# A change to a kernel

A Trainium2 kernel in raw Bass. Each change is traced through the code before it is run; then its result is given, and at the end why.

## The inputs

From the reference program:

~~~python
kernel_name = 'mk_conv_seq_d2_conv_nchw128_3ca195'
~~~

The reference program's inputs, by name, type and shape:

~~~text
x: float32 [32, 128, 56, 56]
L0_conv_dw_kernel: float32 [128, 1, 7, 7]
L0_conv_dw_bias: float32 [128]
L0_conv_ln_gamma: float32 [128]
L0_conv_ln_beta: float32 [128]
L0_conv_Wg: float32 [128, 8]
L0_conv_bg: float32 [8]
L0_conv_W1: float32 [8, 128, 512]
L0_conv_b1: float32 [8, 512]
L0_conv_W2: float32 [8, 512, 128]
L0_conv_b2: float32 [8, 128]
L0_conv_layer_scale: float32 [128, 1, 1]
L1_conv_w1: float32 [8, 128]
L1_conv_b1: float32 [8]
L1_conv_g1: float32 [8]
L1_conv_be1: float32 [8]
L1_conv_m1: float32 [8]
L1_conv_v1: float32 [8]
L1_conv_wh: float32 [128, 8]
L1_conv_bh: float32 [128]
L1_conv_ww: float32 [128, 8]
L1_conv_bw: float32 [128]
L1_conv_wc: float32 [128, 128, 3, 3]
L1_conv_bc: float32 [128]
L1_conv_g2: float32 [128]
L1_conv_be2: float32 [128]
L1_conv_m2: float32 [128]
L1_conv_v2: float32 [128]
~~~

## The kernel

This version passes the check below. Parts that the changes do not touch are left out, as marked.

~~~python
# ... lines 1 to 5 stand in the diff
BF16 = mybir.dt.bfloat16
U32 = mybir.dt.uint32
I32 = mybir.dt.int32
U16 = mybir.dt.uint16
ALU = mybir.AluOpType
ACT = mybir.ActivationFunctionType
AX_X = mybir.AxisListType.X
C = 128
# ... lines 14 to 19 left out
E = 8
NH = 4
KT = 49
CHK = 7
NCHK = KT // CHK
BLOCKS = 4
# ... lines 26 to 32 stand in the diff
POSITIONS_USED = 130
FIRST_BLOCK = 1 + CLASSES
LEAST_BLOCKS = FIRST_BLOCK + 784
ROWS = 128 * (LEAST_BLOCKS + CLASSES)
FIRST_PART = 13
def plan(n_images):
# ... lines 39 to 43 left out
    return dict(N=n_images, T=tokens, CAP=cap, PR=pairs, J=pairs * KT, LAST=blocks - (TILES - 1) * BLOCKS)
class Steps:
    def __init__(self, eng, sem, per_round):
        self.eng, self.sem, self.per_round, self.base, self.k = eng, sem, per_round, 0, 0
# ... lines 48 to 50 left out
    def done(self, ins):
        self.k += 1
        ins.then_inc(self.sem, 1)
        self.eng.wait_ge(self.sem, self.base + self.k)
def column(v):
    return v.rearrange("(c o) -> c o", o=1)
def row(v, partitions):
    return v.rearrange("(a c) -> a c", a=1).to_broadcast([partitions, v.shape[0]])
def set_identity(pool, ident, sem):
    pool.memset(ident, 0.0).then_inc(sem, 1)
    pool.wait_ge(sem, 1)
    pool.affine_select(out=ident, in_=ident, compare_op=ALU.not_equal, fill=1.0, base=0,
                       pattern=[[-1, 128]], channel_multiplier=1).then_inc(sem, 1)
def conv_norm_phase(nc, s, x, dw_kernel, dw_bias, bands, conv, xn, ln_gamma, ln_beta, Wg, bg, logits):
    N, PR = s["N"], s["PR"]
# ... lines 66 to 85 left out
    with ExitStack() as ctx:
        sb = lambda name, shape, dt=F32: ctx.enter_context(nc.sbuf_tensor(name, shape, dt))
        sem = lambda name: ctx.enter_context(nc.semaphore(name))
# ... lines 89 to 110 left out
        taps_in, bias_in, vec_in = sem("taps_in"), sem("bias_in"), sem("vec_in")
        band_set, band_out, margins_set = sem("band_set"), sem("band_out"), sem("margins_set")
        ident_set, ones_set, turner_set, sums_done, shift_set = map(
            sem, ("ident_set", "ones_set", "turner_set", "sums_done_n", "shift_set"))
# ... lines 115 to 133 left out
        def half_stored(eng, hf):
            for b in range(RB):
                eng.wait_ge(rows_out[b], 32 * (NPAIR // RB) * (hf + 1))
        @block.sync
        def _(sp):
            sp.dma_start(taps[:], dw_kernel.rearrange("c o kh kw -> c (o kh kw)").rearrange("c (kh kw) -> c kh kw", kh=KS)).then_inc(taps_in, 16)
            sp.dma_start(bias_all[:], row(dw_bias, 128)).then_inc(bias_in, 16)
# ... lines 141 to 201 left out
        def _(pool):
            pool.memset(turner[:, 0:C], -1.0 / C).then_inc(ident_set, 1)
            pool.wait_ge(ident_set, 1)
            pool.affine_select(out=turner[:, 0:C], in_=turner[:, 0:C], compare_op=ALU.not_equal, fill=1.0 - 1.0 / C, base=0,
                               pattern=[[-1, C]], channel_multiplier=1).then_inc(ident_set, 1)
# ... lines 207 to 251 left out
        def _(act):
            act.wait_ge(margins_set, 1)
            act.wait_ge(bias_in, 16)
# ... lines 255 to 303 left out
        def _(pe):
# ... lines 305 to 336 left out
            pe.wait_ge(ident_set, 2)
# ... lines 338 to 343 left out
                        pe.wait_ge(rows_ready, NPAIR)
                    chunk(i - LAG)
# ... lines 346 to 353 stand in the diff
        self.xn, self.xy, self.slots = xn, xy, slots
        self.chunks = s["PR"] * NCHK
        self.chunk = [sb(f"chunk{i}", [128, CHK, C]) for i in range(self.STAGED)]
        self.twice = [sb(f"twice{i}", [128, CHK, 2, C]) for i in range(self.DOUBLED)]
        self.chunk_in = [sem(f"chunk_in{i}") for i in range(self.STAGED)]
        self.copied = sem("copied")
        self.scattered = [sem(f"scattered{i}") for i in range(self.DOUBLED)]
        self.chunks_scattered = sem("chunks_scattered")
    def load(self, pool, n):
        g, ch = divmod(n, NCHK)
        i = n % self.STAGED
        pool.dma_start(self.chunk[i][:].rearrange("p k c -> p (k c)"),
                       self.xn[g * 128:(g + 1) * 128, ch * CHK * C:(ch + 1) * CHK * C]).then_inc(self.chunk_in[i], 16)
    def landed(self, pool, n):
        turn, i = divmod(n, self.DOUBLED)
        pool.wait_ge(self.scattered[i], (turn + 1) * CHK * 16)
        pool.sem_inc(self.chunks_scattered, 1)
    def put(self, pool, n, limit):
        i, d = n % self.STAGED, n % self.DOUBLED
        pool.wait_ge(self.chunk_in[i], (n // self.STAGED + 1) * 16)
        if n >= self.DOUBLED:
            pool.wait_ge(self.scattered[d], (n // self.DOUBLED) * CHK * 16)
        pool.tensor_copy(self.twice[d][:], self.chunk[i][:].unsqueeze(2).to_broadcast([128, CHK, 2, C])).then_inc(self.copied, 1)
        pool.wait_ge(self.copied, n + 1)
        if n + self.STAGED < self.chunks:
            self.load(pool, n + self.STAGED)
        for j in range(CHK):
            at = j * self.chunks + n
            pool.indirect_dma_start(
                out=self.xy[:, :], out_offset=bass.IndirectOffsetOnAxis(ap=self.slots[:, at:at + 1], axis=0),
# ... lines 384 to 387 left out
class Picks:
    def __init__(self, nc, ctx, s, gates):
        sb = lambda name, shape, dt=F32: ctx.enter_context(nc.sbuf_tensor(name, shape, dt))
# ... lines 391 to 396 stand in the diff
        self.where = sb("where", [128, POSITIONS, 2, E], U32)
# ... lines 398 to 404 stand in the diff
    EV = EG // 2
# ... lines 406 to 409 left out
    RANK_GROUPS = [(c, min(c + 5, ALL)) for c in range(0, ALL, 5)]
# ... lines 411 to 415 left out
    EDGE = E * MARKS
    assert MARKS * STEP == GR
    with ExitStack() as ctx:
        sb = lambda name, shape, dt=F32: ctx.enter_context(nc.sbuf_tensor(name, shape, dt))
        sem = lambda name: ctx.enter_context(nc.semaphore(name))
        area = sb("area", [128, 3 * E * J])
        prio = area[:, 0:E * J].rearrange("p (e j) -> p e j", e=E)
        temp = area[:, E * J:2 * E * J]
        late = area[:, 2 * E * J:3 * E * J].bitcast(BF16)
        pick = [late[:, c * E * J:(c + 1) * E * J].rearrange("p (e j) -> p e j", e=E) for c in (1, 0)]
# ... lines 426 to 437 stand in the diff
        code, code0 = (t[:].rearrange("p (k g) -> p k g", k=CHK) for t in (picks.code, picks.code0))
        slots_k = slots[:].rearrange("p (k g) -> p k g", k=CHK)
# ... lines 440 to 451 stand in the diff
        zeros = sb("zeros", [128, 2 * C])
# ... lines 453 to 462 left out
        fresh, done_by, shift = (spent[:, i * E * EDGE:(i + 1) * E * EDGE].rearrange("p (e i) -> p e i", e=E) for i in range(3))
        free = area[:, ALL * J // 2:]
# ... lines 465 to 469 left out
        tails_u = sb("tails_u", [128, CLASSES], U32)
# ... lines 471 to 474 left out
        total = ctx.enter_context(nc.psum_tensor("total", [128, GROUPS, 512], F32))
        lower = ctx.enter_context(nc.psum_tensor("lower", [128, 2, 512], F32))
        sums = ctx.enter_context(nc.psum_tensor("sums", [128, 2, 512], F32))
        extra = ctx.enter_context(nc.psum_tensor("extra", [128, 2, 512], F32))
        sum_bank = [sums[:, 0, :], sums[:, 1, :], lower[:, 0, :], lower[:, 1, :]]
        early_bank = total[:, 1, :]
        low_bank = [total[:, 0, :], extra[:, 0, :], extra[:, 1, :], sums[:, 0, :], sums[:, 1, :], lower[:, 0, :], lower[:, 1, :]]
        mid_ready, signs_ready, count_ready, total_ready = (
            [sem(f"{n}{h}") for h in range(GROUPS)] for n in ("mid_ready", "signs_ready", "count_ready", "total_ready"))
        consts_set, ramps_set, dve_step, exp_ask, exp_done, above_counted, above_total, zeros_set = map(
            sem, ("consts_set", "ramps_set", "dve_step", "exp_ask", "exp_done", "above_counted", "above_total", "zeros_set"))
        pool_step = sem("pool_step")
        ties_set, ties_summed, flags_set, class_summed, sums_copied, class_lower, placed = map(
# ... lines 488 to 493 stand in the diff
        def by_token(t):
            return t.unsqueeze(1).to_broadcast([128, E, J])
        def group(t, h):
# ... lines 497 to 513 stand in the diff
            sp.wait_ge(zeroed, 48 + 16 * CLASSES)
        @block.gpsimd
        def _(pool):
# ... lines 517 to 522 stand in the diff
                pool.memset(enough[:, h * EG + EV:(h + 1) * EG], float(2 * CAP - 128 * J))
            pool.memset(cand[:], 0.5)
# ... lines 525 to 530 left out
            limit = pool.to_reg(ROWS - 1)
            for n in range(scatter.STAGED):
                scatter.load(pool, n)
# ... lines 534 to 558 left out
            pool.wait_ge(zeroed, 48 + 16 * CLASSES)
# ... lines 560 to 563 left out
        def _(act):
            act.wait_ge(exp_ask, 1)
            act.activation(top[1], top[1], ACT.Exp).then_inc(exp_done, 1)
            for r in range(SEARCH_STEPS):
                for h in range(GROUPS):
                    act.wait_ge(mid_ready[h], r + 1)
                    for i in range(EG - EV):
                        e = h * EG + EV + i
                        last = act.activation(junk[:, e, :], prio[:, e, :], ACT.Sign, bias=minus_mid[:, e:e + 1],
                                              accum_out=count[:, e:e + 1])
                    last.then_inc(signs_ready[h], 1)
            act.wait_ge(ramps_set, 1)
            for i, (c0, c1) in enumerate(SUM_GROUPS):
                act.wait_ge(class_summed, 1 + i)
                for c in range(c0, c1):
                    last = act.activation(run[:, c, 1:GR + 1], sum_bank[i % 4][:, (c - c0) * GR:(c - c0 + 1) * GR], ACT.Copy,
# ... lines 580 to 582 left out
            act.wait_ge(zeroed, 48)
            clear_tails(act, CLASSES // 2, CLASSES)
            act.wait_ge(table_set, 1)
            act.dma_start(tables.where[0:1, 0:128, :, :], where_rows[:, 0, :, :]).then_inc(table_out, 16)
            act.dma_start(tables.where[0:1, 128:POSITIONS, :, :], where_rows[0:REST, 1, :, :]).then_inc(table_out, 16)
            act.dma_start(chunks_row[0:1, 0:128, :], chunks_f[:, 0, :]).then_inc(table_out, 16)
            act.dma_start(chunks_row[0:1, 128:POSITIONS, :], chunks_f[0:REST, 1, :]).then_inc(table_out, 16)
# ... lines 590 to 595 stand in the diff
                    pe.wait_ge(count_ready[h], r + 1)
                    pe.wait_ge(signs_ready[h], r + 1)
                    pe.matmul(total[:, h, 0:EG], ones[:], group(count, h), start=True, stop=True).then_inc(total_ready[h], 1)
            pe.wait_ge(above_counted, 1)
            pe.matmul(total[:, 0, 0:E], ones[:], count[:], start=True, stop=True).then_inc(above_total, 1)
            pe.wait_ge(ramps_set, 1)
            pe.wait_ge(ties_set, 1)
            for out, by in ((sums, ones_b), (lower, below_b)):
                for h in range(2):
                    for k in range(CHK):
                        last = pe.matmul(out[:, h, 0:EG * GR], by[:], tie[:, h * EG:(h + 1) * EG, k, :],
                                         start=(k == 0), stop=(k == CHK - 1))
            last.then_inc(ties_summed, 1)
            for i, (c0, c1) in enumerate(SUM_GROUPS):
# ... lines 610 to 619 left out
            def class_ranks(i):
                c0, c1 = RANK_GROUPS[i]
# ... lines 622 to 633 left out
        def _(dve):
            own = Steps(dve, dve_step, 10 ** 6)
            do = own.done
            def fold(out, of, op, temp, n, parts=1):
# ... lines 638 to 641 left out
                do(last)
                do(dve.tensor_tensor(quarter, half[:, 0:2, :], half[:, 2:4, :], op))
# ... lines 644 to 667 stand in the diff
                        dve.wait_ge(total_ready[h], r)
                        do(dve.tensor_tensor(group(hit, h), total[:, h, 0:EG], group(enough, h), ALU.is_ge))
                        if r == 1:
                            do(dve.scalar_tensor_tensor(group(enough, h), group(hit, h), 4.0 * 128 * J, group(enough, h),
# ... lines 672 to 677 left out
                    for i in range(EV):
                        e = h * EG + i
                        last = dve.tensor_scalar(junk[:, e, :], prio[:, e, :], cand[:, e:e + 1], 0.0, ALU.is_ge, ALU.add,
                                                 accum_out=count[:, e:e + 1])
# ... lines 682 to 685 left out
            do(dve.scalar_tensor_tensor(bound[:], hit[:], 0.5 ** SEARCH_STEPS, low[:], ALU.mult, ALU.add))
            for e in range(E):
# ... lines 688 to 694 stand in the diff
            do(dve.memset(ahead[:, :, 0, :], 0.0))
            for e in range(E):
                last = dve.tensor_scalar(tie[:, e], prio_k[:, e], bound[:, e:e + 1], 2.0 ** e, ALU.is_equal, ALU.mult)
            last.then_inc(ties_set, 1)
            for e in range(E):
                last = dve.tensor_scalar(kept[:, e], prio_k[:, e], bound[:, e:e + 1], 2.0 ** e, ALU.is_gt, ALU.mult)
            do(last)
            dve.wait_ge(ties_set, 1)
            for k in range(1, CHK):
                do(dve.tensor_tensor(ahead[:, :, k], ahead[:, :, k - 1], tie[:, :, k - 1], ALU.add))
# ... lines 705 to 717 left out
            def bits(out, of, temp):
                do(dve.tensor_tensor(temp[:, 0:4], of[:, 0:4], of[:, 4:8], ALU.add))
                do(dve.tensor_tensor(temp[:, 4:6], temp[:, 0:2], temp[:, 2:4], ALU.add))
                do(dve.tensor_tensor(out, temp[:, 4], temp[:, 5], ALU.add))
# ... lines 722 to 727 left out
            def place_classes(bank, before, c0, c1, g0, g1):
                G = g1 - g0
                ranks = bank[:, 0:(c1 - c0) * G].rearrange("p (c g) -> p c g", g=G)
                do(dve.tensor_tensor(ranks, ranks, before, ALU.add))
                for c in range(c0, c1):
                    do(dve.copy_predicated(place[:, :, g0:g1], flags[:, c, :, g0:g1].bitcast(U16),
                                           ranks[:, c - c0, :].unsqueeze(1).to_broadcast([128, CHK, G])))
                dve.sem_inc(placed, 1)
            def rank_within(g0, g1):
                for d in range(1, CHK):
                    out = inner[:, 1:, g0:g1] if d == 1 else same[:, 0:CHK - d, g0:g1]
                    do(dve.tensor_tensor(out, code[:, d:, g0:g1], code[:, 0:CHK - d, g0:g1], ALU.is_equal))
# ... lines 740 to 742 left out
                do(dve.tensor_tensor(slots_k[:, :, g0:g1], place[:, :, g0:g1], inner[:, :, g0:g1], ALU.add))
            def whole_part(t):
# ... lines 745 to 752 stand in the diff
            do(dve.tensor_copy(block_in[:, 1:], blocks_c[:]))
            do(dve.tensor_tensor_scan(block_in[:], one_c[:], block_in[:], 0.0, ALU.mult, ALU.add))
# ... lines 755 to 760 left out
            dve.tensor_scalar(tails_u[0:1, :], tail_block[0:1, :], 128.0, None, ALU.mult).then_inc(tails_set, 1)
# ... lines 762 to 766 left out
            dve.wait_ge(class_lower, 1)
            place_classes(early_bank, early_run[:, :, 0:G0], 0, ALL, 0, G0)
# ... lines 769 to 774 stand in the diff
            whole_part(marks[:, :, 1:MARKS])
            do(dve.tensor_tensor(marks[:, :, MARKS], block_at, blocks_c[:], ALU.add))
# ... lines 777 to 783 left out
            do(dve.tensor_tensor(fresh, seen[:, :, E:], seen[:, :, 0:EDGE], ALU.subtract))
            do(dve.tensor_tensor_scan(flat(done_by), flat(edge_on[:]), flat(fresh), 0.0, ALU.mult, ALU.add))
# ... lines 786 to 788 left out
            do(dve.tensor_tensor(flat(fresh)[:, 0:last_i], flat(shift)[:, 1:], flat(shift)[:, 0:last_i], ALU.subtract))
            for h in range(2):
                do(dve.tensor_scalar(rank[:, h, :], done_by[:, :, EDGE - 1], rank_base[:, h:h + 1], None, ALU.add))
            for h in range(2):
                for e in range(E):
                    at = rank[:, h, e:e + 1]
# ... lines 795 to 800 left out
            do(dve.tensor_tensor(address[:], address[:], origin[:].unsqueeze(1).to_broadcast([128, 2, E]), ALU.add))
# ... lines 802 to 808 left out
            do(dve.tensor_tensor(used[:], used[:], dump[:].unsqueeze(1).to_broadcast([128, 2, E]), ALU.mult))
            dve.tensor_tensor(where_rows[:, :, 1, :], address[:], used[:], ALU.add).then_inc(table_set, 1)
            for i, (c0, c1) in enumerate(RANK_GROUPS):
                dve.wait_ge(class_lower, 2 + i)
                place_classes(low_bank[i % len(low_bank)], run[:, c0:c1, G0:GR], c0, c1, G0, GR)
            dve.wait_ge(placed, 1 + NRG)
            set_slots(G0, GR)
# ... lines 816 to 822 stand in the diff
    RING = E
    AHEAD = 5
    chunks_scattered = scatter.chunks_scattered
    with ExitStack() as ctx:
        sb = lambda name, shape, dt=F32: ctx.enter_context(nc.sbuf_tensor(name, shape, dt))
        sem = lambda name: ctx.enter_context(nc.semaphore(name))
        halves = xy.rearrange("r (h c) -> (r h) c", h=2)
# ... lines 830 to 840 stand in the diff
        hid = [sb(f"hid{h}", [128, NH, NT]) for h in range(2)]
        yt = [sb(f"yt{h}", [C, NT]) for h in range(2)]
        xt_ps = [ctx.enter_context(nc.psum_tensor(f"xt_ps{h}", [128, 512], F32)) for h in range(2)]
# ... lines 844 to 851 stand in the diff
        hid_done, hid_ready = sem("hid_done"), sem("hid_ready")
        y_done, yt_ready = sem("y_done"), sem("yt_ready")
        back_done, out_ready = sem("back_done"), sem("out_ready")
        block = ctx.enter_context(nc.Block())
        def rounds(eng, turn):
            for e in range(E):
                turn(e, e, 0, True, False, False)
            with eng.Fori(1, TILES - 2) as q:
# ... lines 860 to 863 left out
            for e in range(E):
# ... lines 865 to 885 stand in the diff
                return [sp.snap(r, donate=True, min_val=0, max_val=2 * ROWS - 256 + 1) for r in regs]
            def load(t, e, q, fresh, blocks):
                i = e % RING
                if not fresh:
                    sp.wait_ge(turned, t - RING + 1)
                at = addresses(q, e, 0, blocks)
                sp.wait_ge(chunks_scattered, sp.value_load(tables.chunks[0:1, bass.ds(q, 1), e:e + 1].rearrange("p q e -> p (q e)"),
                                                           min_val=1, max_val=PR * NCHK))
                for k in range(blocks):
                    sp.dma_start(rows_in[i][:, k, :], halves[bass.ds(at[k], 256), :].rearrange("(p h) c -> p h c", h=2)[:, 0, :]
                                 ).then_inc(tile_in[i], 16)
            def store(t, e, q, blocks):
                i = e % RING
                sp.wait_ge(out_ready, t + 1)
                at = addresses(q, e, 1, blocks)
                for k in range(blocks):
                    sp.dma_start(halves[bass.ds(at[k], 256), :].rearrange("(p h) c -> p h c", h=2)[:, 0, :], rows_out[i][:, k, :]
# ... lines 903 to 905 left out
            def turn(t, e, q, first, last, before_last):
                if not (last and e + AHEAD >= E):
                    wraps = e + AHEAD >= E
                    load(t + AHEAD, (e + AHEAD) % E, q + wraps, first and not wraps,
# ... lines 910 to 912 left out
            for i in range(RING):
# ... lines 914 to 930 stand in the diff
                    pe.wait_ge(xt_ready, t - 1)
                for k in range(blocks):
                    last = pe.transpose(xt_ps[e % 2][:, k * 128:(k + 1) * 128], rows_in[e][:, k, :], ident[:])
                last.then_inc(turned, 1)
            def up(t, e, fresh, cols):
                pe.wait_ge(xt_ready, t + 1)
                for f in range(NH):
                    if not fresh:
                        pe.wait_ge(hid_ready, t * NH + f - NH + 1)
# ... lines 940 to 946 stand in the diff
                    last = pe.matmul(y_ps[:, 0:cols], w2_sb[e][:, f, :], hid[e % 2][:, f, 0:cols],
                                     start=(f == 0), stop=(f == NH - 1))
                last.then_inc(y_done, 1)
            def columns_to_rows(t, e, fresh, blocks):
                pe.wait_ge(yt_ready, t + 1)
                if not fresh:
                    pe.wait_ge(out_ready, t)
                for k in range(blocks):
                    last = pe.transpose(back_ps[:, k, :], yt[e % 2][:, k * 128:(k + 1) * 128], ident[:])
                last.then_inc(back_done, 1)
            rows_to_columns(0, 0, 0, True, BLOCKS)
            def turn(t, e, q, first, last, before_last):
                blocks = LAST if last else BLOCKS
                wraps = e + 1 == E
                up(t, e, first and e == 0, blocks * 128)
                if not (last and wraps):
                    rows_to_columns(t + 1, (e + 1) % E, q + wraps, first and e == 0,
                                    LAST if last or before_last and wraps else BLOCKS)
                if not (first and e < 1):
                    down(t - 1, (e - 1) % E, first and e == 1, (blocks if e >= 1 else BLOCKS) * 128)
                if not (first and e < 2):
                    columns_to_rows(t - 2, (e - 2) % E, first and e == 2, blocks if e >= 2 else BLOCKS)
# ... lines 969 to 971 left out
            columns_to_rows(end - 2, E - 2, False, LAST)
# ... lines 973 to 979 stand in the diff
                    if f == 0 and not (first and e < 2):
                        act.wait_ge(y_done, t - 1)
                    act.wait_ge(hid_done, t * NH + f + 1)
                    act.activation(hid[e % 2][:, f, 0:cols], hid_ps[f][:, 0:cols], ACT.Gelu,
                                   bias=b1_cols[:, e * NH + f:e * NH + f + 1]).then_inc(hid_ready, 1)
# ... lines 985 to 997 stand in the diff
                    dve.wait_ge(hid_done, t * NH - NH)
                dve.tensor_copy(xt[e % 2][:, 0:cols], xt_ps[e % 2][:, 0:cols]).then_inc(xt_ready, 1)
            def scale(t, e, fresh, cols):
                dve.wait_ge(y_done, t + 1)
                if not fresh:
                    dve.wait_ge(back_done, t - 1)
                dve.tensor_scalar(yt[e % 2][:, 0:cols], y_ps[:, 0:cols], b2_cols[:, e:e + 1], scale_col[:, 0:1],
                                  ALU.add, ALU.mult).then_inc(yt_ready, 1)
            def result(t, e, q, fresh, blocks):
                dve.wait_ge(back_done, t + 1)
                if not fresh:
                    dve.wait_ge(tile_out[e], q * (16 * BLOCKS))
                dve.tensor_copy(rows_out[e][:, 0:blocks, :], back_ps[:, 0:blocks, :]).then_inc(out_ready, 1)
            def split_gates():
                own = Steps(dve, gate_step, 10 ** 6)
                do = own.done
                code, code0 = picks.code, picks.code0
# ... lines 1015 to 1042 left out
def output_phase(nc, s, x, xn, xy, ln_beta, slots, gates, logits, out, p):
    PR, N = s["PR"], s["N"]
# ... lines 1045 to 1056 left out
    with ExitStack() as ctx:
        sb = lambda name, shape, dt=F32: ctx.enter_context(nc.sbuf_tensor(name, shape, dt))
        sem = lambda name: ctx.enter_context(nc.semaphore(name))
        ident = sb("ident_o", [128, 128])
# ... lines 1061 to 1087 left out
        ident_set, const_in, eps_set, const_turned, const_copied, const_step, root_ask, root_done, const_ready, margins_set, zero_set = map(
# ... lines 1089 to 1096 left out
        dve_step = sem("dve_o_step")
# ... lines 1098 to 1110 left out
        def _(sp):
# ... lines 1112 to 1114 left out
            for group in (vec, small):
                for n, dst in group.items():
                    sp.dma_start(dst[:], column(p[n])).then_inc(const_in, 16)
            def load_z(g, ch, first):
                if not first:
                    sp.wait_ge(tp_done, (g - 1) * NCHK + ch + 1)
                sp.dma_start(z[ch], xn[bass.ds(g * 128, 128), ch * CC:(ch + 1) * CC]).then_inc(xn_in[ch], 16)
            def load_x(g, b):
                sp.dma_start(summed[b][:].rearrange("c (n q) -> c n q", n=2),
                             x_v[:, bass.ds(g * 2, 2), :]).then_inc(x_in[b], 16)
# ... lines 1125 to 1138 left out
        def _(pool):
# ... lines 1140 to 1144 left out
            def set_index(n, slot):
                pool.tensor_tensor(index[slot][:], slots[:].rearrange("p (k g) -> p k g", k=CHK)[:, :, n],
                                   zero[:].to_broadcast([128, CHK]), ALU.add).then_inc(index_set, 1)
# ... lines 1148 to 1170 left out
        def _(pe):
            pe.wait_ge(ident_set, 2)
            pe.wait_ge(const_in, 17 * 16)
            wc_v = wc_rows.rearrange("o (c t) -> o t c", t=9)
            for t in range(9):
                if t >= 1:
                    pe.wait_ge(const_copied, t)
                pe.transpose(cpre[:, 0:C], wc_v[:, t, :], ident[:]).then_inc(const_turned, 1)
# ... lines 1179 to 1181 left out
            pe.transpose(cpre[0:RED, 256:384], ww_rows[:], ident[:]).then_inc(const_turned, 1)
# ... lines 1183 to 1196 left out
            def body(g, b, first, last_pair, first_prev=False):
# ... lines 1198 to 1203 left out
                for ch in range(NCHK):
# ... lines 1205 to 1214 left out
                    if ch in LAST_CHUNK:
                        bank(img, i)
                        bank(img, i + 1)
                        at = g * 2 + img
                        pe.wait_ge(pooled_ready, at + 1)
                        pe.matmul(ap[0:RED, 0:A], w1_t[:], pooled[:], start=True, stop=True).then_inc(att1_done, 1)
                        bank(img, i + 2)
                        pe.wait_ge(att_ready, at + 1)
# ... lines 1223 to 1239 left out
        def _(act):
# ... lines 1241 to 1245 left out
            def conv_out(g, b, i, fresh):
# ... lines 1247 to 1254 left out
                act.dma_start(out_v[:, bass.ds(g * 2 + img, 1), hb * HB * W:(hb + 1) * HB * W],
                              outb[o][:].unsqueeze(1)).then_inc(out_done[o], 16)
            def weights(at):
                act.wait_ge(att2_done, at + 1)
# ... lines 1259 to 1286 left out
        def _(dve):
# ... lines 1288 to 1300 left out
            own = Steps(dve, const_step, 10 ** 6)
# ... lines 1302 to 1308 left out
            do(dve.tensor_tensor(shift1[:], small["b1"][:], small["m1"][:], ALU.subtract))
# ... lines 1310 to 1333 left out
            def attend(g, b, img, last):
                at = g * 2 + img
# ... lines 1336 to 1346 left out
                dve.wait_ge(att1_done, at + 1)
# ... lines 1348 to 1353 left out
                dve.wait_ge(weigh_ready, at + 1)
# ... lines 1355 to 1358 left out
                dve.wait_ge(half_scaled, at + 1)
# ... lines 1360 to 1369 left out
def build(nc, x, dw_kernel, dw_bias, ln_gamma, ln_beta, Wg, bg, W1, b1, W2, b2, layer_scale,
          w1, ab1, g1, be1, m1, v1, wh, bh, ww, bw, wc, bc, g2, be2, m2, v2, out):
    s = plan(x.shape[0])
    bands = nc.dram_tensor("bands", (C * KS, 2 * H), F32).ap()
    conv = nc.dram_tensor("conv", (2, C, H, s["N"] // 2 * W), F32).ap()
    xy = nc.dram_tensor("xy", (ROWS + 1, 2 * C), F32).ap()
    xn = nc.dram_tensor("xn", (s["PR"] * 128, KT * C), F32).ap()
    with ExitStack() as ctx:
        logits = ctx.enter_context(nc.sbuf_tensor("logits", [128, E, s["J"]], F32))
        conv_norm_phase(nc, s, x, dw_kernel, dw_bias, bands, conv, xn, ln_gamma, ln_beta, Wg, bg, logits)
# ... lines 1380 to 1389 stand in the diff
_INS = ["x"] + ["L0_conv_" + n for n in ("dw_kernel", "dw_bias", "ln_gamma", "ln_beta", "Wg", "bg", "W1", "b1", "W2", "b2", "layer_scale")] \
    + ["L1_conv_" + n for n in ("w1", "b1", "g1", "be1", "m1", "v1", "wh", "bh", "ww", "bw", "wc", "bc", "g2", "be2", "m2", "v2")]
def kernel(**inputs):
    import numpy as _np
    import concourse.bacc as _bacc
    from concourse import mybir as _mybir
    from concourse.bass_utils import run_bass_kernel_spmd as _run
    nc = _bacc.Bacc("TRN2", target_bir_lowering=False, num_devices=1)
    arrays, args = {}, []
    for name in _INS:
        a = _np.ascontiguousarray(inputs[name])
        arrays[f"in_{name}_dram"] = a
        args.append(nc.dram_tensor(f"in_{name}_dram", a.shape, _mybir.dt.from_np(a.dtype), kind="ExternalInput").ap())
    shape = inputs["x"].shape
    args.append(nc.dram_tensor("out_dram", shape, _mybir.dt.float32, kind="ExternalOutput").ap())
# ... lines 1405 to 1407 left out
~~~

## The check

Each version is built for the chip and then run in the instruction-level simulator with its race detector on. The run must end, and the outputs must be finite and agree with the reference within bounds. A version can fail by a data race, a semaphore race, a deadlock, NaN or inf, wrong values, a read of memory that it has not written, or a refusal by the build. The simulator fills memory that was never written with NaN and refuses most reads of bytes that still belong to an earlier tile. The race detector takes semaphore waits and drains, with what follows from them, as order. Queue order serves between TensorE's matmuls and transposes, except in the row-tile case below; on another engine it does not order a compute instruction's write after an earlier compute instruction's read, whatever the distance. It also counts as data races, when nothing orders them, two engines on one PSUM bank and 32-partition quadrant, reads included; two matmuls from different row tiles of one tiling mode into one bank and quadrant; and two Pool instructions in which different Q7 cores both read or both write the same 16 partitions, the cores being counted from each operand's start partition. A wait on an engine's compute instruction covers its earlier compute instructions. Most reads of SBUF or PSUM bytes last written under another tensor's name are refused, padding included.

## Change 1, to the kernel above

~~~diff
--- before.py
+++ after.py
@@ -1,5 +1,5 @@
 from contextlib import ExitStack
-from itertools import count
+import itertools
 import concourse.bass as bass
 from concourse import mybir
 F32 = mybir.dt.float32
@@ -26,7 +26,7 @@
 LN_EPS = 1e-6
 BN_EPS = 1e-5
 SEARCH_STEPS = 24
-EARLY = 8
+EARLY = 6
 CLASSES = E * (E + 1) // 2
 TILES = 33
 POSITIONS = TILES * BLOCKS
@@ -346,8 +346,8 @@
             for m in range(PER_HALF, CHUNKS):
                 chunk(m)
 class Scatter:
-    STAGED = 3
-    DOUBLED = 3
+    STAGED = 2
+    DOUBLED = 2
     def __init__(self, nc, ctx, s, xn, xy, slots):
         sb = lambda name, shape, dt=F32: ctx.enter_context(nc.sbuf_tensor(name, shape, dt))
         sem = lambda name: ctx.enter_context(nc.semaphore(name))
@@ -391,6 +391,13 @@
         J = s["J"]
         self.top = [gates[:, c, :] for c in range(2)]
         self.code, self.code0 = (sb(n, [128, J], BF16) for n in ("code", "code0"))
+class Experts:
+    def __init__(self, nc, ctx):
+        sb = lambda name, shape, dt=F32: ctx.enter_context(nc.sbuf_tensor(name, shape, dt))
+        self.w1_sb = [sb(f"w1_sb{e}", [C, NH * 128]) for e in range(E)]
+        self.b1_rows, self.b2_rows, self.scale_col = sb("b1_rows", [E * NH, 128]), sb("b2_rows", [E, C]), sb("scale_col", [C, 1])
+        self.b1_cols, self.b2_cols, self.beta_e = sb("b1_cols", [128, E * NH]), sb("b2_cols", [C, E]), sb("beta_e", [C, 1])
+        self.ident = sb("ident_e", [128, 128])
 class Tables:
     def __init__(self, nc, ctx, s):
         sb = lambda name, shape, dt: ctx.enter_context(nc.sbuf_tensor(name, shape, dt))
@@ -398,7 +405,7 @@
         self.chunks = sb("chunks_of_tile", [128, TILES, E], U32)
 def class_of(a, b):
     return a * E - a * (a - 1) // 2 + b - a
-def route_phase(nc, s, logits, xy, slots, picks, tables, scatter):
+def route_phase(nc, s, logits, xy, slots, picks, tables, experts, scatter, ln_beta, W1, b1, b2, layer_scale):
     PR, J, CAP = s["PR"], s["J"], s["CAP"]
     GROUPS = 2
     EG = E // GROUPS
@@ -426,12 +433,12 @@
         whole = area[:].bitcast(BF16)
         assert ALL * J <= 5 * E * J
         flags = whole[:, 0:ALL * J].rearrange("p (c k g) -> p c k g", c=ALL, k=CHK)
-        junk = sb("junk", [128, E, J], BF16)
         both = logits[:].rearrange("p e j -> p (e j)").bitcast(BF16)
         by_chunk = lambda t: t.rearrange("p e (k g) -> p e k g", k=CHK)
         tie = by_chunk(both[:, 0:E * J].rearrange("p (e j) -> p e j", e=E))
         kept = by_chunk(both[:, E * J:2 * E * J].rearrange("p (e j) -> p e j", e=E))
         temp_b = temp.bitcast(BF16)
+        junk = temp_b[:, E * J:2 * E * J].rearrange("p (e j) -> p e j", e=E)
         ahead = by_chunk(temp_b[:, 0:E * J].rearrange("p (e j) -> p e j", e=E))
         taken = by_chunk(temp_b[:, E * J:2 * E * J].rearrange("p (e j) -> p e j", e=E))
         top = picks.top
@@ -440,12 +447,15 @@
         first, rel = (sb(n, [128, J]) for n in ("first", "rel"))
         place = first[:].rearrange("p (k g) -> p k g", k=CHK)
         same, inner = (rel[:].bitcast(BF16)[:, i * J:(i + 1) * J].rearrange("p (k g) -> p k g", k=CHK) for i in range(2))
+        w1_sb, b1_rows, b2_rows, scale_col, b1_cols, b2_cols, beta_e, ident = (
+            experts.w1_sb, experts.b1_rows, experts.b2_rows, experts.scale_col, experts.b1_cols, experts.b2_cols, experts.beta_e,
+            experts.ident)
         ones, ones_b = sb("ones_r", [128, 128]), sb("ones_b", [128, 128], BF16)
         below_b = sb("below_b", [128, 128], BF16)
         bound, low, cand, count, hit, need, minus_mid, enough, weight = (
             sb(n, [128, E]) for n in ("bound", "low", "cand", "count", "hit", "need", "minus_mid", "enough", "weight"))
         keep_on, early_on = sb("keep_on", [128, ALL, GR + 1], BF16), sb("early_on", [128, ALL, G0 + 1], BF16)
-        junk_f = junk[:].rearrange("p e j -> p (e j)").bitcast(F32)
+        junk_f = late[:, 0:E * J].bitcast(F32)
         tie_run = junk_f[:, 0:E * (GR + 1)].rearrange("p (e g) -> p e g", e=E)
         tie_from = junk_f[:, E * (GR + 1):E * (2 * GR + 1)].rearrange("p (e g) -> p e g", e=E)
         run, early_run = sb("run", [128, ALL, GR + 1]), sb("early_run", [128, ALL, G0 + 1])
@@ -488,6 +498,8 @@
             sem, ("ties_set", "ties_summed", "flags_set", "class_summed", "sums_copied", "class_lower", "placed"))
         tails_set, table_set, table_out, zeroed = map(sem, ("tails_set", "table_set", "table_out", "zeroed"))
         early_set = sem("early_set")
+        ident_set, bias_in, bias_turned, shift_done, bias_set, w1_in = map(
+            sem, ("ident_e_set", "bias_in", "bias_turned", "shift_done", "bias_set", "w1_in"))
         block = ctx.enter_context(nc.Block())
         def flat(t):
             return t.rearrange("p c g -> p (c g)")
@@ -497,17 +509,27 @@
             return t[:, h * EG:(h + 1) * EG]
         def by_expert(a):
             return [(a, slice(a, E), slice(class_of(a, a), class_of(a, a) + E - a))]
+        numbers = itertools.count()
         def clear_tails(eng, c0, c1):
-            for c in range(c0, c1):
-                at = eng.value_load(tails_u[0:1, c:c + 1], min_val=0, max_val=ROWS - 128)
-                eng.dma_start(xy[bass.ds(at, 128), :], zeros[:]).then_inc(zeroed, 16)
+            for a in range(c0, c1, 9):
+                at = [eng.alloc_register(f"tail{next(numbers)}") for c in range(a, a + 9)]
+                eng.reg_load(at, tails_u[0:1, a:a + 9])
+                for r in at:
+                    eng.dma_start(xy[bass.ds(eng.snap(r, donate=True, min_val=0, max_val=ROWS - 128), 128), :], zeros[:]
+                                  ).then_inc(zeroed, 16)
         @block.sync
         def _(sp):
             sp.wait_ge(zeros_set, 1)
-            for b0, b1 in ((0, FIRST_BLOCK), (LEAST_BLOCKS, ROWS // 128)):
-                sp.dma_start(xy[b0 * 128:b1 * 128, :].rearrange("(a p) c -> p a c", p=128),
-                             zeros[:].unsqueeze(1).to_broadcast([128, b1 - b0, 2 * C])).then_inc(zeroed, 16)
+            for r0, r1 in ((0, FIRST_BLOCK), (LEAST_BLOCKS, ROWS // 128)):
+                sp.dma_start(xy[r0 * 128:r1 * 128, :].rearrange("(a p) c -> p a c", p=128),
+                             zeros[:].unsqueeze(1).to_broadcast([128, r1 - r0, 2 * C])).then_inc(zeroed, 16)
             sp.dma_start(xy[ROWS:ROWS + 1, :], zeros[0:1, :]).then_inc(zeroed, 16)
+            sp.dma_start(b1_rows[:], b1.rearrange("e (q f) -> (e q) f", q=NH)).then_inc(bias_in, 16)
+            sp.dma_start(b2_rows[:], b2).then_inc(bias_in, 16)
+            sp.dma_start(beta_e[:], column(ln_beta)).then_inc(bias_in, 16)
+            sp.dma_start(scale_col[:], layer_scale.rearrange("c a b -> c (a b)")).then_inc(bias_in, 16)
+            for e in range(E):
+                sp.dma_start(w1_sb[e][:], W1[e]).then_inc(w1_in, 16)
             sp.wait_ge(zeroed, 48)
             sp.wait_ge(tails_set, 1)
             clear_tails(sp, 0, CLASSES // 2)
@@ -517,6 +539,7 @@
             step = Steps(pool, pool_step, 10 ** 6)
             do = step.done
             pool.memset(zeros[:], 0.0).then_inc(zeros_set, 1)
+            set_identity(pool, ident[:], ident_set)
             pool.memset(ones[:], 1.0)
             for h in range(GROUPS):
                 pool.memset(enough[:, h * EG:h * EG + EV], float(CAP))
@@ -590,6 +613,16 @@
             act.wait_ge(table_out, 64)
         @block.tensor
         def _(pe):
+            pe.wait_ge(ident_set, 2)
+            pe.wait_ge(bias_in, 64)
+            pe.transpose(extra[:, 0, 0:E * NH], b1_rows[:], ident[0:E * NH, 0:E * NH])
+            pe.transpose(extra[:, 0, 128:128 + E], b2_rows[:], ident[0:E, 0:E]).then_inc(bias_turned, 1)
+            pe.wait_ge(w1_in, E * 16)
+            for e in range(E):
+                for f in range(NH):
+                    last = pe.matmul(extra[:, 1, e * NH + f:e * NH + f + 1], w1_sb[e][:, f * 128:(f + 1) * 128], beta_e[:],
+                                     start=True, stop=True)
+            last.then_inc(shift_done, 1)
             pe.wait_ge(consts_set, 2)
             for r in range(SEARCH_STEPS):
                 for h in range(GROUPS):
@@ -644,24 +677,30 @@
                 do(dve.tensor_tensor(out, quarter[:, 0, :], quarter[:, 1, :], op))
             for c in range(2):
                 fold(top[c], logits, ALU.max, temp, J)
-                do(dve.tensor_tensor(junk[:], logits[:], by_token(top[c]), ALU.is_equal))
+                do(dve.tensor_tensor(junk, logits[:], by_token(top[c]), ALU.is_equal))
                 do(dve.tensor_copy(pick[c][:, 0, :], junk[:, 0, :]))
                 for e in range(1, E):
                     do(dve.tensor_tensor(pick[c][:, e, :], pick[c][:, e - 1, :], junk[:, e, :], ALU.add))
-                do(dve.scalar_tensor_tensor(pick[c], pick[c], 1.0, junk[:], ALU.is_equal, ALU.mult))
+                do(dve.scalar_tensor_tensor(pick[c], pick[c], 1.0, junk, ALU.is_equal, ALU.mult))
                 if c == 0:
                     do(dve.scalar_tensor_tensor(logits[:], pick[0], -3.0e38, logits[:], ALU.mult, ALU.add))
             dve.tensor_tensor(top[1], top[1], top[0], ALU.subtract).then_inc(exp_ask, 1)
-            do(dve.tensor_tensor(junk[:], pick[0], pick[1], ALU.add))
+            do(dve.tensor_tensor(junk, pick[0], pick[1], ALU.add))
             dve.wait_ge(exp_done, 1)
             do(dve.tensor_scalar(rel[:], top[1], 1.0, None, ALU.add))
             do(dve.reciprocal(top[0], rel[:]))
             do(dve.tensor_tensor(top[1], top[1], top[0], ALU.mult))
             do(dve.tensor_scalar(first[:], top[0], -0.5, None, ALU.add))
-            do(dve.scalar_tensor_tensor(prio, junk[:], -1.0, by_token(first[:]), ALU.add, ALU.add))
+            do(dve.scalar_tensor_tensor(prio, junk, -1.0, by_token(first[:]), ALU.add, ALU.add))
             dve.wait_ge(consts_set, 2)
             for h in range(GROUPS):
                 dve.sem_inc(mid_ready[h], 1)
+            dve.wait_ge(bias_turned, 1)
+            dve.tensor_copy(b1_cols[:], extra[:, 0, 0:E * NH]).then_inc(bias_set, 1)
+            dve.tensor_copy(b2_cols[:], extra[:, 0, 128:128 + E]).then_inc(bias_set, 1)
+            dve.wait_ge(shift_done, 1)
+            dve.wait_ge(bias_set, 2)
+            dve.tensor_tensor(b1_cols[:], b1_cols[:], extra[:, 1, 0:E * NH], ALU.add).then_inc(bias_set, 1)
             for r in range(SEARCH_STEPS):
                 for h in range(GROUPS):
                     if r:
@@ -688,7 +727,7 @@
                 last = dve.tensor_scalar(junk[:, e, :], prio[:, e, :], bound[:, e:e + 1], 0.0, ALU.is_gt, ALU.add,
                                          accum_out=count[:, e:e + 1])
             last.then_inc(above_counted, 1)
-            prio_k, pick0_k, junk_k = by_chunk(prio), by_chunk(pick[0]), by_chunk(junk[:])
+            prio_k, pick0_k = by_chunk(prio), by_chunk(pick[0])
             dve.wait_ge(ramps_set, 1)
             dve.memset(inner[:, 0, :], 0.0)
             dve.memset(place, 0.0)
@@ -745,8 +784,6 @@
                 do(dve.tensor_scalar(t, t, MAGIC, None, ALU.add))
                 do(dve.tensor_scalar(t, t, MAGIC, None, ALU.subtract))
             rank_within(0, GR)
-            do(dve.tensor_tensor(junk_k, pick0_k, kept, ALU.mult))
-            bits(code0, junk_k, junk_k)
             dve.wait_ge(sums_copied, len(SUM_GROUPS))
             do(dve.tensor_scalar(blocks_c[:], rows_c[:, 0:CLASSES], 1.0 / 128, 127.0 / 128 - 0.5 + 1.0 / 256, ALU.mult, ALU.add))
             whole_part(blocks_c[:])
@@ -769,6 +806,8 @@
             dve.wait_ge(placed, 1)
             set_slots(0, G0)
             dve.sem_inc(early_set, 1)
+            do(dve.tensor_tensor(tie, pick0_k, kept, ALU.mult))
+            bits(code0, tie, tie)
             do(dve.tensor_tensor_scan(flat(run[:]), flat(keep_on[:]), flat(run[:]), 0.0, ALU.mult, ALU.add))
             dve.tensor_copy(marks[:, :, 0], block_at)
             do(dve.tensor_scalar(marks[:, :, 1:MARKS], run[:, 0:CLASSES, STEP:GR:STEP], 1.0 / 128, -0.5 + 1.0 / 256, ALU.mult, ALU.add))
@@ -816,7 +855,7 @@
             dve.wait_ge(table_out, 64)
             dve.tensor_reduce(tables.chunks[0:1, :, :], chunks_row[0:1, :, :].rearrange("p (q j) e -> p q e j", j=BLOCKS),
                               AX_X, ALU.max)
-def expert_phase(nc, s, xy, picks, gates, tables, scatter, ln_beta, W1, b1, W2, b2, layer_scale):
+def expert_phase(nc, s, xy, picks, gates, tables, experts, scatter, W2):
     PR, J, LAST = s["PR"], s["J"], s["LAST"]
     NT = BLOCKS * 128
     FAR_KEY = 512.0
@@ -830,11 +869,8 @@
         code1, key0, key1, swap = (sb(n, [128, J], BF16) for n in ("code1", "key0", "key1", "swap"))
         weight0 = sb("weight0", [128, J])
         gate_step = sem("gate_step")
-        w1_sb = [sb(f"w1_sb{e}", [C, NH * 128]) for e in range(E)]
+        w1_sb, b1_cols, b2_cols, scale_col, ident = experts.w1_sb, experts.b1_cols, experts.b2_cols, experts.scale_col, experts.ident
         w2_sb = [sb(f"w2_sb{e}", [128, NH, C]) for e in range(E)]
-        b1_rows, b2_rows, scale_col = sb("b1_rows", [E * NH, 128]), sb("b2_rows", [E, C]), sb("scale_col", [C, 1])
-        b1_cols, b2_cols, beta_e = sb("b1_cols", [128, E * NH]), sb("b2_cols", [C, E]), sb("beta_e", [C, 1])
-        ident = sb("ident_e", [128, 128])
         rows_in = [sb(f"rows_in{i}", [128, BLOCKS, C]) for i in range(RING)]
         rows_out = [sb(f"rows_out{i}", [128, BLOCKS, C]) for i in range(RING)]
         xt = [sb(f"xt{h}", [C, NT]) for h in range(2)]
@@ -844,8 +880,7 @@
         hid_ps = [ctx.enter_context(nc.psum_tensor(f"hid_ps{f}", [128, 512], F32)) for f in range(NH)]
         y_ps = ctx.enter_context(nc.psum_tensor("y_ps", [128, 512], F32))
         back_ps = ctx.enter_context(nc.psum_tensor("back_ps", [128, BLOCKS, C], F32))
-        ident_set, bias_in, bias_turned, shift_done, bias_set, weights_in = map(
-            sem, ("ident_e_set", "bias_in", "bias_turned", "shift_done", "bias_set", "weights_in"))
+        w2_in = sem("w2_in")
         tile_in = [sem(f"tile_in{i}") for i in range(RING)]
         tile_out = [sem(f"tile_out{i}") for i in range(RING)]
         turned, xt_ready = sem("turned_e"), sem("xt_ready")
@@ -865,21 +900,15 @@
                 turn((TILES - 1) * E + e, e, TILES - 1, False, True, False)
         @block.gpsimd
         def _(pool):
-            set_identity(pool, ident[:], ident_set)
             limit = pool.to_reg(ROWS - 1)
             for n in range(EARLY, PR * NCHK):
                 scatter.put(pool, n, limit)
             scatter.landed(pool, PR * NCHK - 1)
         @block.sync
         def _(sp):
-            sp.dma_start(b1_rows[:], b1.rearrange("e (q f) -> (e q) f", q=NH)).then_inc(bias_in, 16)
-            sp.dma_start(b2_rows[:], b2).then_inc(bias_in, 16)
-            sp.dma_start(beta_e[:], column(ln_beta)).then_inc(bias_in, 16)
-            sp.dma_start(scale_col[:], layer_scale.rearrange("c a b -> c (a b)")).then_inc(bias_in, 16)
             for e in range(E):
-                sp.dma_start(w1_sb[e][:], W1[e]).then_inc(weights_in, 16)
-                sp.dma_start(w2_sb[e][:], W2[e].rearrange("(q f) c -> f q c", q=NH)).then_inc(weights_in, 16)
-            numbers = count()
+                sp.dma_start(w2_sb[e][:], W2[e].rearrange("(q f) c -> f q c", q=NH)).then_inc(w2_in, 16)
+            numbers = itertools.count()
             def addresses(q, e, way, blocks):
                 regs = [sp.alloc_register(f"row{next(numbers)}") for k in range(blocks)]
                 sp.reg_load(regs, tables.where[0:1, bass.ds(q * BLOCKS, blocks), way, e])
@@ -914,17 +943,6 @@
                 sp.wait_ge(tile_out[i], 16 * (BLOCKS * (TILES - 1) + LAST))
         @block.tensor
         def _(pe):
-            pe.wait_ge(ident_set, 2)
-            pe.wait_ge(bias_in, 64)
-            pe.transpose(xt_ps[0][:, 0:E * NH], b1_rows[:], ident[0:E * NH, 0:E * NH])
-            pe.transpose(xt_ps[0][:, 128:128 + E], b2_rows[:], ident[0:E, 0:E]).then_inc(bias_turned, 1)
-            pe.wait_ge(weights_in, 2 * E * 16)
-            for e in range(E):
-                for f in range(NH):
-                    last = pe.matmul(y_ps[:, e * NH + f:e * NH + f + 1], w1_sb[e][:, f * 128:(f + 1) * 128], beta_e[:],
-                                     start=True, stop=True)
-            last.then_inc(shift_done, 1)
-            pe.wait_ge(bias_set, 3)
             def rows_to_columns(t, e, q, fresh, blocks):
                 pe.wait_ge(tile_in[e], q * (16 * BLOCKS) + 16 * blocks)
                 if not fresh:
@@ -940,7 +958,9 @@
                     pe.matmul(hid_ps[f][:, 0:cols], w1_sb[e][:, f * 128:(f + 1) * 128], xt[e % 2][:, 0:cols],
                               start=True, stop=True).then_inc(hid_done, 1)
             def down(t, e, fresh, cols):
-                if not fresh:
+                if fresh:
+                    pe.wait_ge(w2_in, E * 16)
+                else:
                     pe.wait_ge(yt_ready, t)
                 pe.wait_ge(hid_ready, t * NH + NH)
                 for f in range(NH):
@@ -973,7 +993,6 @@
             columns_to_rows(end - 1, E - 1, False, LAST)
         @block.scalar
         def _(act):
-            act.wait_ge(bias_set, 3)
             def turn(t, e, q, first, last, before_last):
                 cols = (LAST if last else BLOCKS) * 128
                 for f in range(NH):
@@ -985,13 +1004,6 @@
             rounds(act, turn)
         @block.vector
         def _(dve):
-            dve.wait_ge(bias_turned, 1)
-            dve.tensor_copy(b1_cols[:], xt_ps[0][:, 0:E * NH]).then_inc(bias_set, 1)
-            dve.tensor_copy(b2_cols[:], xt_ps[0][:, 128:128 + E]).then_inc(bias_set, 1)
-            dve.wait_ge(shift_done, 1)
-            dve.wait_ge(bias_set, 2)
-            dve.tensor_tensor(b1_cols[:], b1_cols[:], y_ps[:, 0:E * NH], ALU.add).then_inc(bias_set, 1)
-            dve.wait_ge(bias_in, 64)
             def columns(t, e, fresh, cols):
                 dve.wait_ge(turned, t + 1)
                 if not fresh:
@@ -1380,10 +1392,10 @@
         slots = ctx.enter_context(nc.sbuf_tensor("slots", [128, s["J"]], U32))
         gates = ctx.enter_context(nc.sbuf_tensor("gates", [128, 2, s["J"]], F32))
         with ExitStack() as own:
-            picks, tables = Picks(nc, own, s, gates), Tables(nc, own, s)
+            picks, tables, experts = Picks(nc, own, s, gates), Tables(nc, own, s), Experts(nc, own)
             scatter = Scatter(nc, own, s, xn, xy, slots)
-            route_phase(nc, s, logits, xy, slots, picks, tables, scatter)
-            expert_phase(nc, s, xy, picks, gates, tables, scatter, ln_beta, W1, b1, W2, b2, layer_scale)
+            route_phase(nc, s, logits, xy, slots, picks, tables, experts, scatter, ln_beta, W1, b1, b2, layer_scale)
+            expert_phase(nc, s, xy, picks, gates, tables, experts, scatter, W2)
         params = dict(w1=w1, b1=ab1, g1=g1, be1=be1, m1=m1, v1=v1, wh=wh, bh=bh, ww=ww, bw=bw, wc=wc, bc=bc,
                       g2=g2, be2=be2, m2=m2, v2=v2)
         output_phase(nc, s, x, xn, xy, ln_beta, slots, gates, logits, out, params)
~~~

### Trace

1. Inventory, in diff order.
   - The import becomes `import itertools`. `EARLY` goes 8 to 6, `STAGED` and `DOUBLED` go 3 to 2.
   - New class `Experts`: eight `w1_sb`, the bias rows and columns, `scale_col`, `beta_e`, `ident_e`, all allocated outside both phases.
   - `route_phase` takes `experts` and the weights. `junk` becomes the upper BF16 half of `temp`. `junk_f` moves onto `late[:, 0:E*J]`. Six semaphores move in.
   - `clear_tails` loads nine registers per `reg_load`. The zero loop is renamed to `r0, r1`. SP loads the biases and W1. Pool sets `ident`.
   - PE transposes into `extra[:, 0]` and multiplies into `extra[:, 1]`. DVE copies and adds the biases before the search.
   - `junk_k` is removed. `code0` is computed in `tie`, after `early_set`.
   - `expert_phase` loses that setup, uses `w2_in`, and waits for it in the fresh `down`.

2. Names. `route_phase` has a tensor `count`, so a bare `count()` there would hit it; `itertools.count()` does not. `b1` is now a parameter read inside `_(sp)`. The old `for b0, b1` would have made it local and an int; `r0, r1` avoids this. `junk` is now an access pattern, and `junk[:, e, :]` still indexes it. Whether a left-out line still uses `junk_k` cannot be seen.

3. Sizes. `LEAST_BLOCKS` has 784 blocks with one xy row per token, so T=100352, J=784, PR=16, chunks=112, GR=112. The tie sums use `EG * GR` = 448 columns, under 512. If `G0` were `EARLY`, the old value 8 would give 5*(112-8)=520 columns in one 512-column bank of `place_classes`, so `G0` looks independent of `EARLY`. Its defining line is left out.

4. Space in the route phase. `Experts` adds 16384+512+512+4+128+32+4+512 = 18088 bytes. `junk` gives back 8*784*2 = 12544, and the scatter buffers 3584+7168 = 10752. The net is -5208 bytes. The expert phase held the expert tensors already and also sheds 10752. Conv and output phases do not hold these. Space closes.

5. Does `junk` in `temp` collide with `fold`? The order is fold into `temp` ending in a `do`, then `junk` written with `do`, then read into `pick[c]` with `do`. For c=1, fold overwrites `junk` only after `scalar_tensor_tensor(pick[c], ...)` has finished. `prio` is area 0:EJ and `pick` is area 2EJ:3EJ, both disjoint from it. The last value read of `junk` is the `prio` instruction, in a `do`, before `mid_ready` lets ACT write `junk`. That closes it.

6. `junk` now shares bytes with `taken`. ACT's last Sign writes go through `signs_ready`, the PE matmul and `total_ready` to DVE. DVE's counting writes end with `above_counted`, PE waits for it and increments `above_total`. The DVE line consuming `above_total` is left out, but `need` rests on that sum and must come before `taken`. `ahead` is the lower BF16 half, disjoint from `junk`.

7. `junk_f` on `late[:, 0:E*J]` is exactly `pick[1]`, because the list runs over (1, 0). `pick[1]` is last read in `tensor_tensor(junk, pick[0], pick[1], ALU.add)`, a `do`. `tie_run` and `tie_from` need 8*225=1800 floats of 3136. Do `flags` overwrite them too early? `flags` covers at least classes 0 to 35, BF16 elements 0 to 36J, while this area starts at 32J. The flags come from the class code, which needs the tie selection first, and the same flags already overwrote `taken` and `prio`. The printed lines show no later read of `tie_from`.

8. Moved `code0`. It reads `pick0_k` (BF16 elements 40J to 48J of `whole`) and `kept`, and writes `tie`. `ALL * J <= 5*E*J` keeps flags off `pick[0]`. `tie` was read by PE up to `ties_summed` and by DVE for `ahead`; both precede ranking. `bits(code0, tie, tie)` writes 0:4 from 0:4 and 4:8 elementwise, then 4:6, then the output, each in `do`. The danger is `free = area[:, ALL*J//2:]`, which includes `pick[0]`, and `spent`, whose base is unseen. The printed uses of `spent` (`fresh`, `done_by`, `shift`) follow the moved lines. Writers into `free` in the left-out lines between remain unseen; no printed one precedes the move.

9. Scatter with two buffers. Puts 0 and 1 wait `chunk_in[0]`, `chunk_in[1]` >= 16. Put 2 waits `chunk_in[0]` >= 32, issued after put 0's copy completed, and `scattered[0]` >= 112, all seven DMAs of chunk 0. Put 6, the first in the expert phase, waits `scattered[0]` >= 336, three turns. Put 111 waits `scattered[1]` >= 55*112; the final `landed(111)` waits 56*112=6272. One outstanding chunk per semaphore means full counts each time. The single final `landed` implies the hidden call in `put` lags by one, which lands on the other semaphore. Every load n+2 goes into the buffer whose copy was just awaited.

10. Tails. `range(0, 18, 9)` and `range(18, 36, 9)` give two loads of nine per engine, so 36 DMAs and `48 + 16*36`. Names from the shared `numbers` differ. Each engine reads its own half of `tails_u`; SP waits `tails_set`, ACT's wait is in left-out lines. Is a nine-register load accepted? The passing code loads four at once; the Trainium skill does not say a limit.

11. Setup order. PE waits `ident_set` 2 and `bias_in` 64, the full count of four DMAs, then transposes into `extra` bank 0. It waits `w1_in` 128 and writes bank 1. DVE waits `bias_turned`, reads bank 0, then waits `shift_done` and `bias_set` 2 before adding bank 1. The DVE reads of bank 0 can overlap PE writes to bank 1, and the Trainium skill's PSUM page makes different banks safe. The add has one PSUM tensor and one SBUF tensor, which is legal.

12. Reuse of `extra` by class ranks. PE gets there only after `above_counted` and `ties_set`, increments on DVE instructions later than the three bias ones, and those waits cover the earlier reads. Circular wait? SP needs only `zeros_set` from Pool before the loads; PE needs SP and Pool; DVE needs PE; ACT needs `mid_ready`, already raised. No cycle.

13. Waits removed with the expert blocks: `ident_set`, `bias_in`, `weights_in`, `shift_done`, `bias_set` 3 and, on DVE, `bias_turned` and `bias_set` 2. The first four are waited in route on PE and DVE. `bias_set` 3 has no direct waiter, but DVE's later increments cover that add, and the block ends before the next phase, as `slots` already needs. `w2_in` is new there: the first use of W2 is `down(0, 0, True, ...)`, which waits `w2_in` 128, the full sum of eight DMAs. SP issues them before any row load.

14. Weighing. No printed line yields a certain fault. The riskiest new access is the late `tensor_tensor(tie, pick0_k, kept, ALU.mult)`. The bound `ALL * J <= 5 * E * J` and the position before `fresh` protect it as far as shown. Smaller risks are a hidden writer in `free`, whose result would be wrong values, and the nine-register load. The forecast is that the version passes.

Verdict before the run: it passes the check (chance of passing: 77 in 100).

### Result

The version passed the check. It also gave the right result on a Trainium2 chip.

## Why change 1 passed

A near version failed with a data race:

~~~text
RaceCondition: Single-core race (core 0)
WRITE(area) without proper synchronization with prior op WRITE(area) which is DVE instruction #1569, but this WRITE is only synchronized with DVE instructions through #1568.
Prior Instruction I-12133 : DVE TensorScalarPtr wait:S[dve_step]>=176 out=[dt.bfloat16@area_set+12544:[[37632, 128], [1, 784]], dt.float32@count_set:[[8, 128], [1, 1]]] in=[dt.float32@area_set:[[18816, 128], [1, 784]], dt.float32@bound_set:[[8, 128], [1, 1]], 0] op0=AluOpType.is_gt reverse0=False op1=AluOpType.add reverse1=False apply_transpose=False is_tensor_scalar_addr=False is_scalar_tensor_tensor=False is_tensor_tensor_scan=False negate_second_output=False 
[cut]
~~~

From that version to this one:

~~~diff
--- before.py
+++ after.py
@@ -439,5 +439,5 @@
         kept = by_chunk(both[:, E * J:2 * E * J].rearrange("p (e j) -> p e j", e=E))
         temp_b = temp.bitcast(BF16)
-        junk = temp_b[:, 0:E * J].rearrange("p (e j) -> p e j", e=E)
+        junk = temp_b[:, E * J:2 * E * J].rearrange("p (e j) -> p e j", e=E)
         ahead = by_chunk(temp_b[:, 0:E * J].rearrange("p (e j) -> p e j", e=E))
         taken = by_chunk(temp_b[:, E * J:2 * E * J].rearrange("p (e j) -> p e j", e=E))
~~~

The tightest place is where `junk` now lives: inside `temp`, beside `ahead` and on the bytes of `taken`. After `bound` is complete, DVE issues eight `is_gt` instructions that write `junk[:, e, :]`. Only the last increments `above_counted`, for which PE waits. DVE has no printed wait on them before `do(dve.memset(ahead[:, :, 0, :], 0.0))`.

The line that keeps this right is `junk = temp_b[:, E * J:2 * E * J]`, because `ahead` is `temp_b[:, 0:E * J]`. The near version put `junk` on `0:E * J`. Its message names the prior write at `area_set+12544`, which is the start of `temp` in BF16 elements (16 * 784), with `bound` and `count`: the first `is_gt` instruction, #1569. The later write was ordered only through #1568. It is likely that memset; the message does not print it.

On the upper half, `junk` shares bytes with `taken` instead. `dve.wait_ge(ties_set, 1)` waits on a later DVE instruction and so covers the eight writes. The writer of `taken` stands in left-out lines, and no printed line before that wait touches it. That a wait on a DVE compute instruction covers DVE's earlier compute instructions, and that queue order alone does not order them, comes from the check's rules and the message.

The trace in hindsight. Step 6 decided it, with "`ahead` is the lower BF16 half, disjoint from `junk`". It did not notice that the eight writes are still unordered at the memset, so this disjointness carries the whole case, and step 14 named another access as riskiest. For `taken`, step 6 leaned on an unprinted `above_total` wait; the printed `ties_set` wait serves.

Step 13 is false in "The first four are waited in route": `weights_in` is gone, replaced by `w1_in` (8 * 16 = 128) in route and `w2_in` (128) in `down`.

Steps 3, 7, 8, 9 and 10 rested partly on left-out lines (`G0`, `tie_from`, writers into `free`, the lagging `landed`, ACT's tails wait). The result settles the nine-register load as accepted and shows no fault from the others in this run.

To carry over. When a scratch buffer of its own is folded into a shared area, find its last unwaited writes on the same engine and check which neighbour's bytes are written before the next wait that covers them.
